# A change to a kernel

A Trainium2 kernel in Tile. Each change is traced through the code before it is run; then its result is given, and at the end why.

## The kernel

This version passes the check below.

~~~python
from contextlib import ExitStack
import concourse.bass as bass
import concourse.tile as tile
from concourse import mybir
from concourse.masks import make_identity
from concourse._compat import with_exitstack
FP = mybir.dt.float32
BF = mybir.dt.bfloat16
I32 = mybir.dt.int32
AF = mybir.ActivationFunctionType
OP = mybir.AluOpType
AX = mybir.AxisListType
EPS = 1.0e-5
P = 128
LIMIT = 2.0e17
NEG = -(2.0 ** 100)
@with_exitstack
def fast(ctx, tc, flag, x, adj, w0, a0, w1, a1, w2, a2, mlp1_w, mlp1_b, mlp2_w, mlp2_b,
         w_fc, a_fc, w_hand, a_hand, out):
    nc = tc.nc
    B, N, F = x.shape
    NT = N // P
    KF = F // P
    H = mlp1_w.shape[1]
    KH = H // P
    NH = a2.shape[0]
    D = F // NH
    NS = 4
    LEAD = 20
    const = ctx.enter_context(tc.tile_pool(name="const", bufs=1))
    work = ctx.enter_context(tc.tile_pool(name="work", bufs=2))
    psum = ctx.enter_context(tc.tile_pool(name="psum", bufs=1, space=bass.MemoryType.PSUM))
    def bank():
        return psum.tile([P, N], FP, tag="b", name="b", bufs=8)
    ident = const.tile([P, P], FP, name="ident")
    make_identity(nc, ident)
    neg_half = const.tile([P, NT], FP, name="neg_half")
    nc.vector.memset(neg_half, -0.5)
    minus1 = const.tile([P, 1], FP, name="minus1")
    nc.vector.memset(minus1, -1.0)
    seen = const.tile([P, 5 * B], FP, name="seen")
    def load_x(b):
        t = work.tile([P, NT, F], FP, tag="x", name="x", bufs=NS + 1)
        nc.sync.dma_start(t, x[b].rearrange("(t p) f -> p t f", p=P))
        return t
    xts = {b: load_x(b) for b in range(NS)}
    def load_a(a, alpha, name):
        ft = a.shape[0] // (2 * P)
        t = const.tile([P, ft, 3], FP, name=name)
        for s, c in ((0, 2), (1, 0)):
            nc.sync.dma_start(
                t[:, :, c:c + 1],
                a[s * ft * P:(s + 1) * ft * P, :].rearrange("(t p) o -> p t o", p=P),
            )
        nc.vector.tensor_scalar_mul(t[:, :, 1:2], t[:, :, 0:1], alpha - 1.0)
        nc.vector.tensor_scalar_mul(t[:, :, 2:3], t[:, :, 2:3], 1.0 - alpha)
        return t
    def project(dst, block, kt, a_cols):
        ft, n = a_cols.shape[1], a_cols.shape[2]
        for k in range(kt):
            p = bank()
            for f in range(ft):
                nc.tensor.transpose(p[:, f * P:(f + 1) * P], block(k, f), ident)
            wT = work.tile([P, N], FP, tag="y", name="wT", bufs=8)
            nc.scalar.copy(wT[:, :ft * P], p[:, :ft * P])
            q = bank()
            for f in range(ft):
                nc.tensor.matmul(
                    q[:, :n], wT[:, f * P:(f + 1) * P], a_cols[:, f, :], start=(f == 0), stop=(f == ft - 1)
                )
            d = dst(k)
            nc.vector.tensor_copy(d, q[:, :n] if len(d.shape) == 2 else q[:, :n].rearrange("p (h c) -> p h c", c=3))
    def load_w(w, a, alpha, name):
        kt, cols = w.shape[0] // P, w.shape[1]
        t = const.tile([P, kt, cols + 3], FP, name=name)
        wr = w.rearrange("(k p) f -> p k f", p=P)
        for c in range(0, cols, F):
            nc.sync.dma_start(t[:, :, c + (3 if c else 0):c + (3 if c else 0) + F], wr[:, :, c:c + F])
        a_cols = load_a(a, alpha, name + "a")
        def block(k, f):
            c = f * P + (3 if f * P >= F else 0)
            return t[:, k, c:c + P]
        project(lambda k: t[:, k, F:F + 3], block, kt, a_cols)
        return t
    W0 = load_w(w0, a0, 0.2, "W0")
    adj_sb = work.tile([P, NT, N], I32, tag="w", name="adj", bufs=5)
    nc.sync.dma_start(adj_sb, adj.rearrange("(t p) j -> p t j", p=P))
    pos = work.tile([P, NT, N], FP, tag="w", name="pos", bufs=5)
    nc.vector.tensor_scalar(pos, adj_sb, 0.0, None, op0=OP.is_gt)
    own = work.tile([P, NT, N], FP, tag="w", name="own", bufs=5)
    nc.gpsimd.affine_select(
        out=own, in_=pos, pattern=[[P, NT], [-1, N]], base=0, channel_multiplier=1,
        compare_op=OP.not_equal, fill=1.0,
    )
    maskT = const.tile([P, NT, N], BF, name="maskT")
    for j in range(NT):
        p = bank()
        for t in range(NT):
            nc.tensor.transpose(p[:, t * P:(t + 1) * P], own[:, t, j * P:(j + 1) * P], ident)
        nc.scalar.copy(maskT[:, j, :], p)
    differ = const.tile([P, 2], FP, name="differ")
    nc.vector.tensor_tensor(own, own, pos, op=OP.subtract)
    nc.vector.tensor_reduce(differ[:, 0:1], own, AX.XY, OP.max)
    nc.vector.tensor_scalar(own, adj_sb, 0.0, None, op0=OP.not_equal)
    nc.vector.tensor_tensor(own, own, pos, op=OP.subtract)
    nc.vector.tensor_reduce(differ[:, 1:2], own, AX.XY, OP.max)
    W1 = load_w(w1, a1, 0.01, "W1")
    CH = D + 3
    W2 = const.tile([P, KF, NH, CH], FP, name="W2")
    raw2 = work.tile([P, KF, F], FP, tag="y2", name="raw2", bufs=4)
    nc.sync.dma_start(raw2, w2.rearrange("(k p) f -> p k f", p=P))
    nc.vector.tensor_copy(W2[:, :, :, :D], raw2.rearrange("p k (h d) -> p k h d", d=D))
    A2 = const.tile([P, KF, NH * 3], FP, name="A2")
    nc.vector.memset(A2, 0.0)
    for h in range(NH):
        t, r = divmod(h * D, P)
        for s, c in ((0, 2), (1, 0)):
            nc.sync.dma_start(
                A2[r:r + D, t, h * 3 + c:h * 3 + c + 1],
                a2[h:h + 1, s * D:(s + 1) * D].rearrange("o d -> d o"),
            )
    A2v = A2.rearrange("p k (h c) -> p (k h) c", c=3)
    nc.vector.tensor_scalar_mul(A2v[:, :, 1:2], A2v[:, :, 0:1], -0.8)
    nc.vector.tensor_scalar_mul(A2v[:, :, 2:3], A2v[:, :, 2:3], 0.8)
    project(lambda k: W2[:, k, :, D:], lambda k, f: raw2[:, k, f * P:(f + 1) * P], KF, A2)
    WM1 = const.tile([P, KF, H], FP, name="WM1")
    nc.sync.dma_start(WM1, mlp1_w.rearrange("(k p) f -> p k f", p=P))
    WFC = load_w(w_fc, a_fc, 0.2, "WFC")
    WM2 = const.tile([P, KH, F], FP, name="WM2")
    nc.sync.dma_start(WM2, mlp2_w.rearrange("(k p) f -> p k f", p=P))
    WHA = load_w(w_hand, a_hand, 0.2, "WHA")
    b1 = const.tile([P, KH], FP, name="bias1")
    b2 = const.tile([P, KF], FP, name="bias2")
    with nc.allow_non_contiguous_dma(reason="bias vectors onto partitions"):
        nc.sync.dma_start(b1, mlp1_b.rearrange("(t p) -> p t", p=P))
        nc.sync.dma_start(b2, mlp2_b.rearrange("(t p) -> p t", p=P))
    def small(shape, name):
        return work.tile([P] + shape, FP, tag=name, name=name, bufs=2 * NS)
    def norm_t(xt):
        st = small([NT, 6], "st")
        mv = small([NT, 2], "mv")
        for t in range(NT):
            nc.vector.bn_stats(st[:, t, :], xt[:, t, :])
            nc.vector.bn_aggr(mv[:, t, :], st[:, t, :])
        rs = small([NT], "rs")
        nc.gpsimd.tensor_scalar_add(rs, mv[:, :, 1], EPS)
        nc.gpsimd.tensor_tensor(rs, rs, neg_half, OP.pow)
        yield
        xn = work.tile([P, NT, F], FP, tag="xn", name="xn", bufs=3)
        for t in range(NT):
            nc.vector.tensor_scalar(
                xn[:, t, :], xt[:, t, :], mv[:, t, 0:1], rs[:, t:t + 1], op0=OP.subtract, op1=OP.mult
            )
        yield
        hT = work.tile([P, KF, N], FP, tag="hT", name="hT", bufs=3)
        for k in range(KF):
            p = bank()
            for t in range(NT):
                nc.tensor.transpose(p[:, t * P:(t + 1) * P], xn[:, t, k * P:(k + 1) * P], ident)
            nc.scalar.activation(hT[:, k, :], p, AF.Relu)
        yield
        return hT
    noted = iter(range(5 * B))
    def note(e):
        c = next(noted)
        nc.vector.tensor_reduce(seen[:, c:c + 1], e, AX.XY, OP.max)
    def values(hT, w):
        v = work.tile([P, NT, F + 3], FP, tag="v", name="v", bufs=3)
        for t in range(NT):
            ps = bank()
            for k in range(KF):
                nc.tensor.matmul(
                    ps[:, :F + 3], hT[:, k, t * P:(t + 1) * P], w[:, k, :], start=(k == 0), stop=(k == KF - 1)
                )
            nc.scalar.activation(v[:, t, F:], ps[:, F:F + 3], AF.Exp)
            pj = v[:, t, F:F + 1]
            nc.scalar.activation(v[:, t, :F], ps[:, :F], AF.Copy, scale=pj)
            if t % 2:
                yield
        note(v[:, :, F:])
        return v
    def linear_t(inT, w, bias, name):
        kt, ft = inT.shape[1], w.shape[2] // P
        o = work.tile([P, ft, N], FP, tag=name, name=name, bufs=2)
        for f in range(ft):
            p = bank()
            for k in range(kt):
                nc.tensor.matmul(p, w[:, k, f * P:(f + 1) * P], inT[:, k, :], start=(k == 0), stop=(k == kt - 1))
            nc.scalar.activation(o[:, f, :], p, AF.Relu, bias=bias[:, f:f + 1])
            yield
        return o
    def weights(r_col, t_col, masked=True):
        r = bank()
        for t in range(NT):
            nc.tensor.transpose(r[:, t * P:(t + 1) * P], r_col(t).to_broadcast([P, P]), ident)
        wt = work.tile([P, NT, N], FP, tag="w", name="w", bufs=5)
        for j in range(NT):
            if masked:
                nc.vector.scalar_tensor_tensor(
                    wt[:, j, :], r, t_col(j), maskT[:, j, :], op0=OP.max, op1=OP.mult
                )
            else:
                nc.vector.tensor_scalar(wt[:, j, :], r, t_col(j), None, op0=OP.max)
        return wt
    def pair():
        return work.tile([P, 2, F], FP, tag="y", name="y", bufs=8)
    def aggregate(p, wt, t, rhs):
        for j in range(NT):
            nc.tensor.matmul(p, wt[:, j, t * P:(t + 1) * P], rhs(j), start=(j == 0), stop=(j == NT - 1))
    def reciprocal(den):
        r = small([1], "rden") if len(den.shape) == 2 else small([NH, 1], "rden4")
        nc.vector.reciprocal(r, den)
        return r
    def plain(hT, w):
        v = yield from values(hT, w)
        wt = weights(lambda t: v[:, t, F + 2:F + 3], lambda j: v[:, j, F + 1:F + 2])
        yield
        return v, wt
    def averages(v, wt, t):
        p = bank()
        aggregate(p[:, :F + 1], wt, t, lambda j: v[:, j, :F + 1])
        return p[:, :F], reciprocal(p[:, F:F + 1])
    def add_elu(xr, r, q):
        nc.vector.scalar_tensor_tensor(r, q, 1.0, r, op0=OP.min, op1=OP.add)
        nc.vector.scalar_tensor_tensor(xr, r, -1.0, xr, op0=OP.add, op1=OP.add)
    def elu2_plus1(r, q):
        nc.vector.tensor_scalar_min(q, q, 1.0)
        nc.scalar.activation(q, q, AF.Exp, bias=minus1)
        nc.gpsimd.tensor_tensor(r, r, q, op=OP.add)
    def layer0(xt):
        v, wt = yield from plain((yield from norm_t(xt)), W0)
        for t0 in range(0, NT, 2):
            r, q = pair(), pair()
            for i in range(2):
                p, rd = averages(v, wt, t0 + i)
                nc.scalar.activation(q[:, i, :], p, AF.Exp, scale=rd)
                nc.scalar.activation(r[:, i, :], p, AF.Relu, scale=rd)
            add_elu(xt[:, t0:t0 + 2, :], r, q)
            yield
    def layer1(xt):
        v, wt = yield from plain((yield from norm_t(xt)), W1)
        for t0 in range(0, NT, 2):
            r = pair()
            for i in range(2):
                p, rd = averages(v, wt, t0 + i)
                nc.scalar.activation(r[:, i, :], p, AF.Relu, scale=rd)
            xr = xt[:, t0:t0 + 2, :]
            nc.gpsimd.tensor_tensor(xr, xr, r, op=OP.add)
            yield
    def layer2(xt):
        hT = yield from norm_t(xt)
        v = work.tile([P, NT, NH, CH], FP, tag="v2", name="v2", bufs=2)
        for t in range(NT):
            ps = bank()
            for k in range(KF):
                nc.tensor.matmul(
                    ps[:, :NH * CH], hT[:, k, t * P:(t + 1) * P], W2[:, k, :, :], start=(k == 0), stop=(k == KF - 1)
                )
            pv = ps[:, :NH * CH].rearrange("p (h c) -> p h c", c=CH)
            nc.scalar.activation(v[:, t, :, D:], pv[:, :, D:], AF.Exp)
            nc.vector.tensor_tensor(
                v[:, t, :, :D], pv[:, :, :D], v[:, t, :, D:D + 1].to_broadcast([P, NH, D]), op=OP.mult
            )
            if t % 2:
                yield
        note(v.rearrange("p t h c -> p (t h) c")[:, :, D:])
        ys = [pair(), pair()]
        for h in range(NH):
            wt = weights(lambda t: v[:, t, h, D + 2:D + 3], lambda j: v[:, j, h, D + 1:D + 2])
            yield
            p = bank()
            for t in range(NT):
                aggregate(p[:, t * (D + 1):(t + 1) * (D + 1)], wt, t, lambda j: v[:, j, h, :D + 1])
            pv = p[:, :NT * (D + 1)].rearrange("p (t c) -> p t c", c=D + 1)
            r = reciprocal(pv[:, :, D:])
            for i in range(2):
                nc.vector.tensor_tensor(
                    ys[i][:, :, h * D:(h + 1) * D], pv[:, 2 * i:2 * i + 2, :D],
                    r[:, 2 * i:2 * i + 2, :].to_broadcast([P, 2, D]), op=OP.mult
                )
            yield
        for i in range(2):
            y, q = ys[i], pair()
            nc.scalar.activation(q, y, AF.Exp)
            nc.scalar.activation(y, y, AF.Relu)
            add_elu(xt[:, 2 * i:2 * i + 2, :], y, q)
        yield
    def layer3(xt):
        oT = yield from linear_t((yield from norm_t(xt)), WM1, b1, "oT")
        v = work.tile([P, NT, H + 3], FP, tag="v3", name="v3", bufs=2)
        for t in range(NT):
            ps = [bank(), bank()]
            for c, n in ((0, F + 3), (1, F)):
                for k in range(KH):
                    nc.tensor.matmul(
                        ps[c][:, :n], oT[:, k, t * P:(t + 1) * P], WFC[:, k, c * (F + 3):c * (F + 3) + n],
                        start=(k == 0), stop=(k == KH - 1),
                    )
            nc.scalar.activation(v[:, t, F:F + 3], ps[0][:, F:F + 3], AF.Exp)
            pj = v[:, t, F:F + 1]
            for c in range(2):
                nc.scalar.activation(
                    v[:, t, c * (F + 3):c * (F + 3) + F], ps[c][:, :F], AF.Copy, scale=pj
                )
            yield
        note(v[:, :, F:F + 3])
        wt = weights(lambda t: v[:, t, F + 2:F + 3], lambda j: v[:, j, F + 1:F + 2], masked=False)
        yield
        ys = []
        for t in range(NT):
            y, q = pair(), pair()
            for c, n in ((0, F + 1), (1, F)):
                ps = bank()
                aggregate(ps[:, :n], wt, t, lambda j: v[:, j, c * (F + 3):c * (F + 3) + n])
                if c == 0:
                    rd = reciprocal(ps[:, F:F + 1])
                nc.scalar.activation(q[:, c, :], ps[:, :F], AF.Exp, scale=rd)
                nc.scalar.activation(y[:, c, :], ps[:, :F], AF.Relu, scale=rd)
            elu2_plus1(y, q)
            ys.append(y)
            yield
        for f in range(KH):
            p = bank()
            for t in range(NT):
                nc.tensor.transpose(
                    p[:, t * P:(t + 1) * P], ys[t].rearrange("p a f -> p (a f)")[:, f * P:(f + 1) * P], ident
                )
            nc.vector.scalar_tensor_tensor(oT[:, f, :], p, -1.0, oT[:, f, :], op0=OP.add, op1=OP.add)
            if f % 2:
                yield
        rT = yield from linear_t(oT, WM2, b2, "rT")
        v, wt = yield from plain(rT, WHA)
        for t0 in range(0, NT, 2):
            y, q = pair(), pair()
            for i in range(2):
                p, rd = averages(v, wt, t0 + i)
                nc.scalar.activation(q[:, i, :], p, AF.Exp, scale=rd)
                nc.scalar.activation(y[:, i, :], p, AF.Relu, scale=rd)
            elu2_plus1(y, q)
            p = bank()
            for i in range(2):
                for k in range(KF):
                    nc.tensor.transpose(
                        p[:, (i * KF + k) * P:(i * KF + k + 1) * P], rT[:, k, (t0 + i) * P:(t0 + i + 1) * P], ident
                    )
            yf = y.rearrange("p a f -> p (a f)")
            nc.vector.scalar_tensor_tensor(yf, p, -1.0, yf, op0=OP.add, op1=OP.add)
            nc.scalar.activation(y, y, AF.Relu)
            xr = xt[:, t0:t0 + 2, :]
            nc.gpsimd.tensor_tensor(xr, xr, y, op=OP.add)
            yield
    def batch(b):
        xt = xts.pop(b)
        for layer in (layer0, layer1, layer2, layer3):
            if layer is layer3 and b + NS < B:
                xts[b + NS] = load_x(b + NS)
            yield from layer(xt)
        nc.sync.dma_start(out[b].rearrange("(t p) f -> p t f", p=P), xt)
    def stream(first):
        for b in range(first, B, NS):
            yield from batch(b)
    live = []
    for i in range(NS):
        live.append(stream(i))
        if i + 1 < NS:
            for _ in range(LEAD):
                for g in live:
                    next(g)
    while live:
        for g in list(live):
            if next(g, live) is live:
                live.remove(g)
    worst = const.tile([P, 3], FP, name="worst")
    nc.vector.tensor_reduce(worst[:, 0:1], seen, AX.X, OP.max)
    nc.vector.tensor_scalar(worst[:, 0:1], worst[:, 0:1], LIMIT, None, op0=OP.is_gt)
    nc.vector.tensor_copy(worst[:, 1:3], differ)
    bad = const.tile([P, 1], FP, name="bad")
    nc.vector.tensor_reduce(bad, worst, AX.X, OP.max)
    p = bank()
    nc.tensor.transpose(p[:1, :P], bad, ident)
    one = const.tile([1, 1], FP, name="one")
    nc.vector.tensor_reduce(one, p[:1, :P], AX.X, OP.max)
    nc.vector.tensor_scalar(flag, one, 0.5, None, op0=OP.is_gt)
@with_exitstack
def general(
    ctx: ExitStack,
    tc: tile.TileContext,
    x: bass.AP,
    adj: bass.AP,
    w0: bass.AP,
    a0: bass.AP,
    w1: bass.AP,
    a1: bass.AP,
    w2: bass.AP,
    a2: bass.AP,
    mlp1_w: bass.AP,
    mlp1_b: bass.AP,
    mlp2_w: bass.AP,
    mlp2_b: bass.AP,
    w_fc: bass.AP,
    a_fc: bass.AP,
    w_hand: bass.AP,
    a_hand: bass.AP,
    out: bass.AP,
):
    nc = tc.nc
    B, N, F = x.shape
    P = 128
    NT = N // P
    KF = F // P
    H = mlp1_w.shape[1]
    KH = H // P
    NH = a2.shape[0]
    D = F // NH
    NS = 1
    const = ctx.enter_context(tc.tile_pool(name="const", bufs=1))
    work = ctx.enter_context(tc.tile_pool(name="work", bufs=2))
    psum = ctx.enter_context(tc.tile_pool(name="psum", bufs=1, space=bass.MemoryType.PSUM))
    def bank_tr():
        return psum.tile([P, NT, P], FP, tag="tr", name="tr", bufs=4)
    def bank_mm():
        return psum.tile([P, N], FP, tag="mm", name="mm", bufs=2)
    def bank_av():
        return psum.tile([P, N], FP, tag="av", name="av", bufs=2)
    ident = const.tile([P, P], FP, name="ident")
    make_identity(nc, ident)
    neg_half = const.tile([P, NT], FP, name="neg_half")
    nc.vector.memset(neg_half, -0.5)
    minus1 = const.tile([P, 1], FP, name="minus1")
    nc.vector.memset(minus1, -1.0)
    adj_sb = work.tile([P, NT, N], I32, tag="u", name="adj", bufs=4)
    nc.sync.dma_start(adj_sb, adj.rearrange("(t p) j -> p t j", p=P))
    m_pos = const.tile([P, NT, N], BF, name="m_pos")
    nc.vector.tensor_scalar(m_pos, adj_sb, 0.0, NEG, op0=OP.is_le, op1=OP.mult)
    m_nz = const.tile([P, NT, N], BF, name="m_nz")
    nc.vector.tensor_scalar(m_nz, adj_sb, 0.0, NEG, op0=OP.is_equal, op1=OP.mult)
    m_self = const.tile([P, NT, N], BF, name="m_self")
    nc.gpsimd.affine_select(
        out=m_self, in_=m_pos, pattern=[[P, NT], [-1, N]], base=0, channel_multiplier=1,
        compare_op=OP.not_equal, fill=0.0,
    )
    row_nz = const.tile([P, NT], FP, name="row_nz")
    nc.vector.tensor_reduce(row_nz, m_nz, AX.X, OP.max)
    nc.vector.tensor_scalar(row_nz, row_nz, -0.5, None, op0=OP.is_gt)
    def load_w(w, name, extra):
        kt, cols = w.shape[0] // P, w.shape[1]
        t = const.tile([P, kt, cols + extra], FP, name=name)
        nc.sync.dma_start(t[:, :, :cols], w.rearrange("(k p) f -> p k f", p=P))
        return t
    def project(dst, wt, a_cols, cols):
        kt, ft, n = wt.shape[1], cols // P, dst.shape[2]
        for k in range(kt):
            p = bank_tr()
            for f in range(ft):
                nc.tensor.transpose(p[:, f, :], wt[:, k, f * P:(f + 1) * P], ident)
            wT = work.tile([P, NT, P], FP, tag="e", name="wT", bufs=4)
            nc.scalar.copy(wT[:, :ft, :], p[:, :ft, :])
            q = bank_mm()
            for f in range(ft):
                nc.tensor.matmul(q[:, :n], wT[:, f, :], a_cols[:, f, :], start=(f == 0), stop=(f == ft - 1))
            nc.vector.tensor_copy(dst[:, k, :], q[:, :n])
    def load_a(a, name):
        ft = a.shape[0] // (2 * P)
        t = const.tile([P, ft, 2], FP, name=name)
        for s in range(2):
            nc.sync.dma_start(
                t[:, :, s:s + 1],
                a[s * ft * P:(s + 1) * ft * P, :].rearrange("(t p) o -> p t o", p=P),
            )
        return t
    W0 = load_w(w0, "W0", 2)
    project(W0[:, :, F:], W0, load_a(a0, "A0"), F)
    W1 = load_w(w1, "W1", 2)
    project(W1[:, :, F:], W1, load_a(a1, "A1"), F)
    W2 = load_w(w2, "W2", 2 * NH)
    A2 = const.tile([P, KF, 2 * NH], FP, name="A2")
    nc.vector.memset(A2, 0.0)
    for h in range(NH):
        t, r = divmod(h * D, P)
        for s in range(2):
            nc.sync.dma_start(
                A2[r:r + D, t, s * NH + h:s * NH + h + 1],
                a2[h:h + 1, s * D:(s + 1) * D].rearrange("o d -> d o"),
            )
    project(W2[:, :, F:], W2, A2, F)
    WM1 = load_w(mlp1_w, "WM1", 0)
    WFC = load_w(w_fc, "WFC", 2)
    project(WFC[:, :, H:], WFC, load_a(a_fc, "AFC"), H)
    WM2 = load_w(mlp2_w, "WM2", 0)
    WHA = load_w(w_hand, "WHA", 2)
    project(WHA[:, :, F:], WHA, load_a(a_hand, "AHA"), F)
    b1 = const.tile([P, KH], FP, name="b1")
    b2 = const.tile([P, KF], FP, name="b2")
    with nc.allow_non_contiguous_dma(reason="bias vectors onto partitions"):
        nc.sync.dma_start(b1, mlp1_b.rearrange("(t p) -> p t", p=P))
        nc.sync.dma_start(b2, mlp2_b.rearrange("(t p) -> p t", p=P))
    def small(shape, name):
        return work.tile([P] + shape, FP, tag=name, name=name, bufs=4)
    def norm_t(xt):
        st = small([NT, 6], "st")
        mv = small([NT, 2], "mv")
        for t in range(NT):
            nc.vector.bn_stats(st[:, t, :], xt[:, t, :])
            nc.vector.bn_aggr(mv[:, t, :], st[:, t, :])
        ve = small([NT], "ve")
        nc.gpsimd.tensor_scalar_add(ve, mv[:, :, 1], EPS)
        rs = small([NT], "rs")
        nc.gpsimd.tensor_tensor(rs, ve, neg_half, OP.pow)
        yield
        xn = work.tile([P, NT, F], FP, tag="xn", name="xn")
        for t in range(NT):
            nc.vector.tensor_scalar(
                xn[:, t, :], xt[:, t, :], mv[:, t, 0:1], rs[:, t:t + 1], op0=OP.subtract, op1=OP.mult
            )
        hT = work.tile([P, KF, N], FP, tag="hT", name="hT")
        for k in range(KF):
            p = bank_tr()
            for t in range(NT):
                nc.tensor.transpose(p[:, t, :], xn[:, t, k * P:(k + 1) * P], ident)
            nc.scalar.activation(hT[:, k, :], p.rearrange("p t i -> p (t i)"), AF.Relu)
        yield
        return hT
    def linear(inT, w, cols):
        kt = inT.shape[1]
        hs = work.tile([P, NT, cols], FP, tag="hs", name="hs", bufs=NS)
        for t in range(NT):
            n = min(cols, N)
            p = bank_mm()
            for k in range(kt):
                nc.tensor.matmul(
                    p[:, :n], inT[:, k, t * P:(t + 1) * P], w[:, k, :n], start=(k == 0), stop=(k == kt - 1)
                )
            if t % 2 == 0:
                nc.scalar.copy(hs[:, t, :n], p[:, :n])
            else:
                nc.vector.tensor_copy(hs[:, t, :n], p[:, :n])
            yield
        if cols > N:
            r = cols - N
            p = bank_mm()
            for t in range(NT):
                for k in range(kt):
                    nc.tensor.matmul(
                        p[:, t * r:(t + 1) * r], inT[:, k, t * P:(t + 1) * P], w[:, k, N:],
                        start=(k == 0), stop=(k == kt - 1),
                    )
            nc.vector.tensor_copy(hs[:, :, N:], p[:, :NT * r].rearrange("p (t r) -> p t r", r=r))
        return hs
    def linear_t(inT, w, bias, name):
        kt, ft = inT.shape[1], w.shape[2] // P
        o = work.tile([P, ft, N], FP, tag=name, name=name, bufs=2)
        for f in range(ft):
            p = bank_mm()
            for k in range(kt):
                nc.tensor.matmul(p, w[:, k, f * P:(f + 1) * P], inT[:, k, :], start=(k == 0), stop=(k == kt - 1))
            nc.scalar.activation(o[:, f, :], p, AF.Relu, bias=bias[:, f:f + 1])
            yield
        return o
    def logits(hs, i_col, j_col, alpha, mask):
        s_i = hs[:, :, i_col]
        p = bank_tr()
        for t in range(NT):
            nc.tensor.transpose(p[:, t, :], hs[:, t, j_col:j_col + 1].to_broadcast([P, P]), ident)
        sj = work.tile([P, N], FP, tag="sj", name="sj", bufs=3)
        nc.scalar.copy(sj, p.rearrange("p t i -> p (t i)"))
        yield
        asi = small([NT], "asi")
        nc.vector.tensor_scalar_mul(asi, s_i, alpha)
        nz = small([NT], "nz")
        nm = small([NT], "nm")
        if mask is None:
            mx = small([1], "mx1")
            nc.vector.tensor_reduce(mx, sj, AX.X, OP.max)
            nc.vector.tensor_scalar(nz, s_i, mx, -1.0, op0=OP.add, op1=OP.mult)
            rows = [sj] * NT
            u = work.tile([P, NT, N], FP, tag="u", name="w", bufs=4)
        else:
            u = work.tile([P, NT, N], FP, tag="u", name="u", bufs=4)
            for t in range(NT):
                nc.gpsimd.tensor_add(u[:, t, :], sj, mask[:, t, :])
            mx = small([NT], "mx")
            nc.vector.tensor_reduce(mx, u, AX.X, OP.max)
            nc.vector.scalar_tensor_tensor(nz, mx, -1.0, s_i, op0=OP.mult, op1=OP.subtract)
            rows = [u[:, t, :] for t in range(NT)]
        nc.vector.scalar_tensor_tensor(nm, nz, alpha, nz, op0=OP.mult, op1=OP.min)
        yield
        return rows, u, asi, nm
    def weights(hs, i_col, alpha, rows, w, asi, nm):
        den = small([NT], "den")
        for t in range(NT):
            e = work.tile([P, N], FP, tag="e", name="e", bufs=4)
            nc.scalar.activation(e, rows[t], AF.Identity, bias=asi[:, t:t + 1], scale=alpha)
            nc.vector.scalar_tensor_tensor(e, rows[t], hs[:, t, i_col:i_col + 1], e, op0=OP.add, op1=OP.max)
            nc.scalar.activation(w[:, t, :], e, AF.Exp, bias=nm[:, t:t + 1], accum_out=den[:, t:t + 1])
            if t % 2:
                yield
        rden = small([NT], "rden")
        nc.vector.reciprocal(rden, den)
        wT = work.tile([P, NT, N], FP, tag="wT", name="wT")
        for j in range(NT):
            p = bank_tr()
            for t in range(NT):
                nc.tensor.transpose(p[:, t, :], w[:, t, j * P:(j + 1) * P], ident)
            src = p.rearrange("p t i -> p (t i)")
            if j % 2 == 0:
                nc.vector.tensor_copy(wT[:, j, :], src)
            else:
                nc.scalar.copy(wT[:, j, :], src)
            if j % 2:
                yield
        return wT, rden
    def attention(hs, i_col, j_col, alpha, mask):
        lg = yield from logits(hs, i_col, j_col, alpha, mask)
        return (yield from weights(hs, i_col, alpha, *lg))
    def aggregate(p, wT, hs, t, c0, c1):
        for j in range(NT):
            nc.tensor.matmul(
                p, wT[:, j, t * P:(t + 1) * P], hs[:, j, c0:c1], start=(j == 0), stop=(j == NT - 1)
            )
    def ytile():
        return work.tile([P, N], FP, tag="y", name="y", bufs=8)
    def etile():
        return work.tile([P, N], FP, tag="el", name="el", bufs=3)
    def elu_plus1(y, twice):
        q = etile()
        nc.vector.tensor_scalar_min(q, y, 0.0)
        nc.scalar.activation(q, q, AF.Exp)
        if twice:
            nc.scalar.activation(q, q, AF.Exp, bias=minus1)
        nc.vector.scalar_tensor_tensor(y, y, 0.0, q, op0=OP.max, op1=OP.add)
    TP = N // F
    def averages(wT, rden, hs, t0):
        p = bank_av()
        for i in range(TP):
            aggregate(p[:, i * F:(i + 1) * F], wT, hs, t0 + i, 0, F)
        y = ytile()
        for i in range(TP):
            s = rden[:, t0 + i:t0 + i + 1]
            nc.vector.tensor_scalar_mul(y[:, i * F:(i + 1) * F], p[:, i * F:(i + 1) * F], s)
        return y
    def rows_of(xt, t0):
        return xt[:, t0:t0 + TP, :].rearrange("p t f -> p (t f)")
    def layer0(xt):
        hs = yield from linear((yield from norm_t(xt)), W0, F + 2)
        wT, rden = yield from attention(hs, F, F + 1, 0.2, m_self)
        for t0 in range(0, NT, TP):
            y = averages(wT, rden, hs, t0)
            elu_plus1(y, False)
            xr = rows_of(xt, t0)
            nc.vector.scalar_tensor_tensor(xr, y, -1.0, xr, op0=OP.add, op1=OP.add)
            yield
    def layer1(xt):
        hs = yield from linear((yield from norm_t(xt)), W1, F + 2)
        wT, rden = yield from attention(hs, F, F + 1, 0.01, m_nz)
        for t0 in range(0, NT, TP):
            y = averages(wT, rden, hs, t0)
            xr = rows_of(xt, t0)
            nc.vector.scalar_tensor_tensor(xr, y, 0.0, xr, op0=OP.max, op1=OP.add)
            yield
    def layer2(xt):
        hs = yield from linear((yield from norm_t(xt)), W2, F + 2 * NH)
        ys = [ytile() for _ in range(0, NT, TP)]
        ahead = yield from logits(hs, F, F + NH, 0.2, m_nz)
        for h in range(NH):
            lg = ahead
            if h + 1 < NH:
                ahead = yield from logits(hs, F + h + 1, F + NH + h + 1, 0.2, m_nz)
            wT, rden = yield from weights(hs, F + h, 0.2, *lg)
            rz = small([NT], "rz")
            nc.vector.tensor_mul(rz, rden, row_nz)
            p = bank_av()
            for t in range(NT):
                aggregate(p[:, t * D:(t + 1) * D], wT, hs, t, h * D, (h + 1) * D)
            for i, y in enumerate(ys):
                t0 = i * TP
                nc.vector.tensor_mul(
                    y.rearrange("p (t f) -> p t f", f=F)[:, :, h * D:(h + 1) * D],
                    p[:, t0 * D:(t0 + TP) * D].rearrange("p (t d) -> p t d", d=D),
                    rz[:, t0:t0 + TP].unsqueeze(2).to_broadcast([P, TP, D]),
                )
            yield
        for i, y in enumerate(ys):
            elu_plus1(y, False)
            xr = rows_of(xt, i * TP)
            nc.vector.scalar_tensor_tensor(xr, y, -1.0, xr, op0=OP.add, op1=OP.add)
            yield
    def layer3(xt):
        oT = yield from linear_t((yield from norm_t(xt)), WM1, b1, "oT")
        hs = yield from linear(oT, WFC, H + 2)
        wT, rden = yield from attention(hs, H, H + 1, 0.2, None)
        ys = []
        for t in range(NT):
            p = bank_av()
            aggregate(p, wT, hs, t, 0, H)
            y = ytile()
            nc.vector.tensor_scalar_mul(y, p, rden[:, t:t + 1])
            elu_plus1(y, True)
            ys.append(y)
            yield
        for f in range(KH):
            p = bank_tr()
            for t in range(NT):
                nc.tensor.transpose(p[:, t, :], ys[t][:, f * P:(f + 1) * P], ident)
            nc.vector.scalar_tensor_tensor(
                oT[:, f, :], p.rearrange("p t i -> p (t i)"), -1.0, oT[:, f, :], op0=OP.add, op1=OP.add
            )
        yield
        rT = yield from linear_t(oT, WM2, b2, "rT")
        hs = yield from linear(rT, WHA, F + 2)
        wT, rden = yield from attention(hs, F, F + 1, 0.2, m_pos)
        for t0 in range(0, NT, TP):
            y = averages(wT, rden, hs, t0)
            elu_plus1(y, True)
            p = bank_tr()
            pf = p.rearrange("p t i -> p (t i)")
            for i in range(TP):
                for k in range(KF):
                    nc.tensor.transpose(
                        p[:, i * KF + k, :], rT[:, k, (t0 + i) * P:(t0 + i + 1) * P], ident
                    )
            nc.vector.scalar_tensor_tensor(y, pf, -1.0, y, op0=OP.add, op1=OP.add)
            xr = rows_of(xt, t0)
            nc.vector.scalar_tensor_tensor(xr, y, 0.0, xr, op0=OP.max, op1=OP.add)
            yield
    with tc.For_i(0, B, 1) as b:
        xt = work.tile([P, NT, F], FP, tag="x", name="x", bufs=1)
        nc.sync.dma_start(xt, x[bass.ds(b, 1)].rearrange("b (t p) f -> p (b t) f", p=P))
        for layer in (layer0, layer1, layer2, layer3):
            for _ in layer(xt):
                pass
        nc.sync.dma_start(out[bass.ds(b, 1)].rearrange("b (t p) f -> p (b t) f", p=P), xt)
@with_exitstack
def kernel_body(ctx: ExitStack, tc: tile.TileContext, *args):
    nc = tc.nc
    keep = ctx.enter_context(tc.tile_pool(name="keep", bufs=1))
    flag = keep.tile([1, 1], I32, name="flag")
    fast(tc, flag, *args)
    bad = nc.values_load(flag[0:1, 0:1], min_val=0, max_val=1)
    with tc.If(bad > 0):
        general(tc, *args)
_INS = [
    "x", "adj", "L0_gnn_W", "L0_gnn_a", "L1_gnn_W", "L1_gnn_a", "L2_gnn_W", "L2_gnn_a",
    "L3_gnn_mlp1_w", "L3_gnn_mlp1_b", "L3_gnn_mlp2_w", "L3_gnn_mlp2_b",
    "L3_gnn_W_fc", "L3_gnn_a_fc", "L3_gnn_W_hand", "L3_gnn_a_hand",
]
def kernel(**inputs):
    import numpy as _np
    import concourse.bacc as _bacc
    from concourse.bass_utils import run_bass_kernel_spmd as _run
    nc = _bacc.Bacc("TRN2", target_bir_lowering=False, num_devices=1)
    arrays, args = {}, []
    for name in _INS:
        a = _np.ascontiguousarray(inputs[name])
        arrays[f"in_{name}_dram"] = a
        args.append(
            nc.dram_tensor(f"in_{name}_dram", a.shape, mybir.dt.from_np(a.dtype), kind="ExternalInput").ap()
        )
    args.append(nc.dram_tensor("out_0_dram", arrays["in_x_dram"].shape, FP, kind="ExternalOutput").ap())
    with tile.TileContext(nc) as tc:
        kernel_body(tc, *args)
    r = _run(nc, [arrays], core_ids=[0])
    return r.results[0]["out_0_dram"]
~~~

## The check

Each version is built for the chip and then run in the instruction-level simulator with its race detector on. The run must end, and the outputs must be finite and agree with the reference within bounds. A version can fail by a data race, a semaphore race, a deadlock, NaN or inf, wrong values, a read of memory that it has not written, or a refusal by the build. The simulator fills memory that was never written with NaN and refuses most reads of bytes that still belong to an earlier tile. Tile gives a tile its slot at its first write; tiles of one tag take their slots in the order in which the code first writes them, while other ready work may be reordered; a deadlock over slots is found when the kernel is built.

## Change 1, to the kernel above

~~~diff
--- before.py
+++ after.py
@@ -30,6 +30,7 @@
     const = ctx.enter_context(tc.tile_pool(name="const", bufs=1))
     work = ctx.enter_context(tc.tile_pool(name="work", bufs=2))
     psum = ctx.enter_context(tc.tile_pool(name="psum", bufs=1, space=bass.MemoryType.PSUM))
+    dram = ctx.enter_context(tc.tile_pool(name="dram", bufs=1, space=bass.MemoryType.DRAM))
     def bank():
         return psum.tile([P, N], FP, tag="b", name="b", bufs=8)
     ident = const.tile([P, P], FP, name="ident")
@@ -61,7 +62,7 @@
             p = bank()
             for f in range(ft):
                 nc.tensor.transpose(p[:, f * P:(f + 1) * P], block(k, f), ident)
-            wT = work.tile([P, N], FP, tag="y", name="wT", bufs=8)
+            wT = work.tile([P, N], FP, tag="y", name="wT", bufs=6)
             nc.scalar.copy(wT[:, :ft * P], p[:, :ft * P])
             q = bank()
             for f in range(ft):
@@ -83,11 +84,11 @@
         project(lambda k: t[:, k, F:F + 3], block, kt, a_cols)
         return t
     W0 = load_w(w0, a0, 0.2, "W0")
-    adj_sb = work.tile([P, NT, N], I32, tag="w", name="adj", bufs=5)
+    adj_sb = work.tile([P, NT, N], I32, tag="w", name="adj", bufs=4)
     nc.sync.dma_start(adj_sb, adj.rearrange("(t p) j -> p t j", p=P))
-    pos = work.tile([P, NT, N], FP, tag="w", name="pos", bufs=5)
+    pos = work.tile([P, NT, N], FP, tag="w", name="pos", bufs=4)
     nc.vector.tensor_scalar(pos, adj_sb, 0.0, None, op0=OP.is_gt)
-    own = work.tile([P, NT, N], FP, tag="w", name="own", bufs=5)
+    own = work.tile([P, NT, N], FP, tag="w", name="own", bufs=4)
     nc.gpsimd.affine_select(
         out=own, in_=pos, pattern=[[P, NT], [-1, N]], base=0, channel_multiplier=1,
         compare_op=OP.not_equal, fill=1.0,
@@ -107,7 +108,7 @@
     W1 = load_w(w1, a1, 0.01, "W1")
     CH = D + 3
     W2 = const.tile([P, KF, NH, CH], FP, name="W2")
-    raw2 = work.tile([P, KF, F], FP, tag="y2", name="raw2", bufs=4)
+    raw2 = work.tile([P, KF, F], FP, tag="hT", name="raw2", bufs=3)
     nc.sync.dma_start(raw2, w2.rearrange("(k p) f -> p k f", p=P))
     nc.vector.tensor_copy(W2[:, :, :, :D], raw2.rearrange("p k (h d) -> p k h d", d=D))
     A2 = const.tile([P, KF, NH * 3], FP, name="A2")
@@ -189,11 +190,17 @@
             nc.scalar.activation(o[:, f, :], p, AF.Relu, bias=bias[:, f:f + 1])
             yield
         return o
-    def weights(r_col, t_col, masked=True):
-        r = bank()
-        for t in range(NT):
-            nc.tensor.transpose(r[:, t * P:(t + 1) * P], r_col(t).to_broadcast([P, P]), ident)
-        wt = work.tile([P, NT, N], FP, tag="w", name="w", bufs=5)
+    def spread(cols):
+        n = cols.shape[1]
+        row = dram.tile([n, NT, P], FP, tag=f"row{n}", name=f"row{n}", bufs=NS)
+        with nc.allow_non_contiguous_dma(reason="a column into a row"):
+            for h in range(n):
+                nc.sync.dma_start(row[h].rearrange("t p -> p t"), cols[:, h, :])
+        return row
+    def weights(row, t_col, masked=True):
+        r = work.tile([P, N], FP, tag="r", name="r", bufs=6)
+        nc.sync.dma_start(r, row.rearrange("t p -> (t p)").partition_broadcast(P))
+        wt = work.tile([P, NT, N], FP, tag="w", name="w", bufs=4)
         for j in range(NT):
             if masked:
                 nc.vector.scalar_tensor_tensor(
@@ -202,8 +209,8 @@
             else:
                 nc.vector.tensor_scalar(wt[:, j, :], r, t_col(j), None, op0=OP.max)
         return wt
-    def pair():
-        return work.tile([P, 2, F], FP, tag="y", name="y", bufs=8)
+    def pair(tag="y"):
+        return work.tile([P, 2, F], FP, tag=tag, name=tag, bufs=6 if tag == "y" else 3)
     def aggregate(p, wt, t, rhs):
         for j in range(NT):
             nc.tensor.matmul(p, wt[:, j, t * P:(t + 1) * P], rhs(j), start=(j == 0), stop=(j == NT - 1))
@@ -213,7 +220,9 @@
         return r
     def plain(hT, w):
         v = yield from values(hT, w)
-        wt = weights(lambda t: v[:, t, F + 2:F + 3], lambda j: v[:, j, F + 1:F + 2])
+        r = spread(v[:, :, F + 2:F + 3].rearrange("p t o -> p o t"))
+        yield
+        wt = weights(r[0], lambda j: v[:, j, F + 1:F + 2])
         yield
         return v, wt
     def averages(v, wt, t):
@@ -230,7 +239,7 @@
     def layer0(xt):
         v, wt = yield from plain((yield from norm_t(xt)), W0)
         for t0 in range(0, NT, 2):
-            r, q = pair(), pair()
+            r, q = pair(), pair("q")
             for i in range(2):
                 p, rd = averages(v, wt, t0 + i)
                 nc.scalar.activation(q[:, i, :], p, AF.Exp, scale=rd)
@@ -264,9 +273,11 @@
             if t % 2:
                 yield
         note(v.rearrange("p t h c -> p (t h) c")[:, :, D:])
+        rows = spread(v[:, :, :, D + 2].rearrange("p t h -> p h t"))
+        yield
         ys = [pair(), pair()]
         for h in range(NH):
-            wt = weights(lambda t: v[:, t, h, D + 2:D + 3], lambda j: v[:, j, h, D + 1:D + 2])
+            wt = weights(rows[h], lambda j: v[:, j, h, D + 1:D + 2])
             yield
             p = bank()
             for t in range(NT):
@@ -280,7 +291,7 @@
                 )
             yield
         for i in range(2):
-            y, q = ys[i], pair()
+            y, q = ys[i], pair("q")
             nc.scalar.activation(q, y, AF.Exp)
             nc.scalar.activation(y, y, AF.Relu)
             add_elu(xt[:, 2 * i:2 * i + 2, :], y, q)
@@ -304,11 +315,12 @@
                 )
             yield
         note(v[:, :, F:F + 3])
-        wt = weights(lambda t: v[:, t, F + 2:F + 3], lambda j: v[:, j, F + 1:F + 2], masked=False)
-        yield
-        ys = []
-        for t in range(NT):
-            y, q = pair(), pair()
+        r = spread(v[:, :, F + 2:F + 3].rearrange("p t o -> p o t"))
+        yield
+        wt = weights(r[0], lambda j: v[:, j, F + 1:F + 2], masked=False)
+        yield
+        for t in range(NT):
+            y, q = pair(), pair("q")
             for c, n in ((0, F + 1), (1, F)):
                 ps = bank()
                 aggregate(ps[:, :n], wt, t, lambda j: v[:, j, c * (F + 3):c * (F + 3) + n])
@@ -317,21 +329,20 @@
                 nc.scalar.activation(q[:, c, :], ps[:, :F], AF.Exp, scale=rd)
                 nc.scalar.activation(y[:, c, :], ps[:, :F], AF.Relu, scale=rd)
             elu2_plus1(y, q)
-            ys.append(y)
-            yield
-        for f in range(KH):
             p = bank()
-            for t in range(NT):
+            for f in range(KH):
                 nc.tensor.transpose(
-                    p[:, t * P:(t + 1) * P], ys[t].rearrange("p a f -> p (a f)")[:, f * P:(f + 1) * P], ident
-                )
-            nc.vector.scalar_tensor_tensor(oT[:, f, :], p, -1.0, oT[:, f, :], op0=OP.add, op1=OP.add)
-            if f % 2:
-                yield
+                    p[:, f * P:(f + 1) * P], y.rearrange("p a f -> p (a f)")[:, f * P:(f + 1) * P], ident
+                )
+            o = oT[:, :, t * P:(t + 1) * P]
+            nc.vector.scalar_tensor_tensor(
+                o, p.rearrange("p (f c) -> p f c", c=P), -1.0, o, op0=OP.add, op1=OP.add
+            )
+            yield
         rT = yield from linear_t(oT, WM2, b2, "rT")
         v, wt = yield from plain(rT, WHA)
         for t0 in range(0, NT, 2):
-            y, q = pair(), pair()
+            y, q = pair(), pair("q")
             for i in range(2):
                 p, rd = averages(v, wt, t0 + i)
                 nc.scalar.activation(q[:, i, :], p, AF.Exp, scale=rd)
~~~

### Trace

1. Hunks in order.
   - A `dram` pool in DRAM is added.
   - `wT` in tag "y" goes from 8 to 6 bufs.
   - Tag "w" goes from 5 to 4 bufs.
   - `raw2` moves from tag "y2" to tag "hT" (3 bufs).
   - `spread` writes columns to a DRAM tile, tag `row{n}`, 4 bufs.
   - `weights` fills an SBUF tile `r` (tag "r", 6 bufs) by DMA instead of transposing into a PSUM bank.
   - `pair` takes a tag: "y" with 6 bufs, "q" with 3.
   - `plain`, `layer2` and `layer3` call `spread` and gain a yield. Layers 0, 2 and 3 take `q` from tag "q".
   - `layer3` transposes each `y` at once instead of keeping four in `ys`.

2. Shapes. `layer3` places `i * KF + k` blocks in one bank and transposes `NT` blocks into `[P, N]`. Together with `general`'s `TP = N // F`, this fits N=512, F=256, H=512, so NT=4, KF=2, KH=4. NH is not printed; 4 (D=64) is used below and 8 is checked as well.

3. Does the row hold the values the transpose gave? The old bank had `r[m, t*P+i] = col(t)[i]`. The new write is `row[h].rearrange("t p -> p t")` from `cols[:, h, :]`, so row[h, t, p] = v[p, t, col]. The read `row.rearrange("t p -> (t p)").partition_broadcast(P)` puts element t*128+p on every partition. For t=0, p=0 that is index 0; for t=2, p=5 it is 261; for t=3, p=127 it is 511. The values are identical.

4. Are the DMA operands legal? The source is [128, 4], partitions in dim 0, and later steps stay within the row of `v`. The destination is DRAM with a 128-element step, each element named once, inside `allow_non_contiguous_dma`. It has 512 single-element runs, 32 per engine over 16 engines, well below the 65,535 limit that the Trainium skill's DMA page gives. The broadcast repeats only its source, which that page allows. In `layer2`, `v[:, :, :, D + 2]` is [P, NT, NH], rearranged to [P, NH, NT], so n=NH and `rows[h]` is [NT, P]. Every h is written by `for h in range(n)`.

5. Could the read from DRAM overtake the write? Both go through `nc.sync`, and the same DMA page says two DMAs on one queue are not ordered without a completion wait. Here `row` is a pool tile: its writes and reads are tile accesses, so a read-after-write edge gets a semaphore. The accesses name the tile itself, not a raw tensor. Closed by `row = dram.tile(...)`.

6. VectorE operands in `weights`. `r` and `maskT` both start at partition 0, as does the scalar column, so no quadrant differs. `r` in SBUF needs no bank. The unmasked `tensor_scalar` is likewise legal.

7. Yields per batch. norm_t gives 3, values 2, spread 1, weights 1, averages 2, so layers 0 and 1 take 9 each. layer2 takes 3+2+1+8+1 = 15. layer3 takes 3+4+4+1+1+4+2+4+2 = 25. The total is 58. Leads of 20 put streams at p, p-20, p-40 and p-60, which modulo 58 are p, p-20, p+18 and p-2.

8. Tag "y", 6 slots: do the held `ys` exhaust it? They are first written in call 26 and last read in call 33. Only streams 0 and 3 overlap there: 4 tiles. A third stream adds one transient `r` or `y`, for 5. In layer3 the four-tile list `ys` is gone, so each `y` ends in its own call. If NH=8 the window is about 15 calls, still below the lead of 20, and again two streams overlap. Six slots suffice.

9. Tag "w", 4 slots. The prologue keeps `adj`, `pos` and `own`: 3. Each stream holds one `wt`: layer0 calls 7-9, layer2 pairs 25-26 and so on, layer3 46-50 and 56-58. Head h's tile has its last read before head h+1's is written. Four streams need at most 4.

10. Tag "v", 3 slots, each tile now held one call longer: calls 4-9, 13-18, 53-58. At p=15 to 18, stream 0, stream 3 (13-16) and stream 1 (53-56) hold one each, while stream 2 is at 33-36 and holds none. That is exactly 3. Around p=55 to 58, stream 2 is at 15-18 and stream 1 at 35-38: again 3. No position gives 4. With NH=8 (period 66), p=15 to 18 has streams 0 and 1 inside and stream 2 near 41-44, so at most 3 as well.

11. Remaining held tags. `hT` is live in calls 3-5, 12-14, 21-23, 36-40; the crossings at p=23 and p=41 give at most 3. `v2` (22-32), `v3` (41-50), `oT` (37-52) and `rT` (51-58) are each shorter than 18 calls, so only streams 0 and 3 overlap: 2 of 2. "r" and "q" live within one call. `row1` lives two calls and `row4` about eight.

12. Tag "x" with 5 slots: the load for b=5 is issued while x0 to x4 are live. It waits for the store of `out[0]`, which does not need that load. Other ready work may go ahead of the blocked load, so no cycle forms. The new `spread` DMAs are ready work of the same sort.

13. `raw2` in "hT": 2 KiB in a 4 KiB slot. It is written by DMA, read by the copy into `W2` and by `project`, all before any `hT`. Nothing else used "y2".

14. layer3's new transpose: p[:, f*128+c] = y[c, f*128+partition]. The output `oT[:, :, t*P:(t+1)*P]` is [P, 4, 128], matching `p.rearrange("p (f c) -> p f c", c=P)`. Over t=0..3 all 512 columns are updated once, before `linear_t(oT, WM2, ...)`. The earlier reads of `oT` for `v` come first in program order, so the in-place write is tracked. One bank holds 4×128 fp32, transposes overwrite, and the only PSUM input of that VectorE instruction is `p`.

15. Space per partition: "y2" -8 KiB, "y" -4, "w" -8, "r" +12, "q" +6, a net -2 KiB.

16. Weighing. No fault survives. The riskiest new access is the DRAM round trip read by `nc.sync.dma_start(r, ...)`. It is closed by `row` being a pool tile whose accesses are tracked. Next is tag "v" at exactly 3 of 3. The forecast is that the version should pass.

Verdict before the run: it passes the check (chance of passing: 83 in 100).

### Result

The version passed the check.

## Why change 1 passed

A near version deadlocked:

~~~text
DeadlockException: Deadlock detected!
Tile x_3297 (needed by I-3298, InstDMACopy from kernel.py::45) is waiting for a slot of tag 'x' (without tag= or offset=, a tile's tag is its name) of pool 'work' (bufs=5); all of that tag's slots are held by x_1458, x_2330, x_3266, x_838, x_86.
Tile y_4003 (needed by I-4013, InstActivation from kernel.py::331) is waiting for a slot of tag 'y' (without tag= or offset=, a tile's tag is its name) of pool 'work' (bufs=8); all of that tag's slots are held by y_3731, y_3732, y_3791, y_3826, y_3847, y_3911, y_3932, y_3982.
[cut]
~~~

From that version to this one:

~~~diff
--- before.py
+++ after.py
@@ -63,5 +63,5 @@
             for f in range(ft):
                 nc.tensor.transpose(p[:, f * P:(f + 1) * P], block(k, f), ident)
-            wT = work.tile([P, N], FP, tag="y", name="wT", bufs=8)
+            wT = work.tile([P, N], FP, tag="y", name="wT", bufs=6)
             nc.scalar.copy(wT[:, :ft * P], p[:, :ft * P])
             q = bank()
@@ -211,5 +211,5 @@
         return wt
     def pair(tag="y"):
-        return work.tile([P, 2, F], FP, tag=tag, name=tag, bufs=8 if tag == "y" else 3)
+        return work.tile([P, 2, F], FP, tag=tag, name=tag, bufs=6 if tag == "y" else 3)
     def aggregate(p, wt, t, rhs):
         for j in range(NT):
@@ -320,5 +320,4 @@
         wt = weights(r[0], lambda j: v[:, j, F + 1:F + 2], masked=False)
         yield
-        ys = []
         for t in range(NT):
             y, q = pair(), pair("q")
@@ -331,15 +330,14 @@
                 nc.scalar.activation(y[:, c, :], ps[:, :F], AF.Relu, scale=rd)
             elu2_plus1(y, q)
-            ys.append(y)
-            yield
-        for f in range(KH):
             p = bank()
-            for t in range(NT):
+            for f in range(KH):
                 nc.tensor.transpose(
-                    p[:, t * P:(t + 1) * P], ys[t].rearrange("p a f -> p (a f)")[:, f * P:(f + 1) * P], ident
-                )
-            nc.vector.scalar_tensor_tensor(oT[:, f, :], p, -1.0, oT[:, f, :], op0=OP.add, op1=OP.add)
-            if f % 2:
-                yield
+                    p[:, f * P:(f + 1) * P], y.rearrange("p a f -> p (a f)")[:, f * P:(f + 1) * P], ident
+                )
+            o = oT[:, :, t * P:(t + 1) * P]
+            nc.vector.scalar_tensor_tensor(
+                o, p.rearrange("p (f c) -> p f c", c=P), -1.0, o, op0=OP.add, op1=OP.add
+            )
+            yield
         rT = yield from linear_t(oT, WM2, b2, "rT")
         v, wt = yield from plain(rT, WHA)
~~~

The weakest place is tag "y" in `layer3`. In the near version `ys.append(y)` kept four `y` tiles per stream, and no bank `p` of transposes could be complete before the fourth `y` was written, since each `f` reads every `ys[t]`. With its extra two yields per batch (60 for NH=4, against three leads of 20), streams 0 and 3 reach that loop together and want eight tiles. The list shows `y_3731` and `y_3732`, adjacent ids, likely the `ys = [pair(), pair()]` of a stream still in `layer2`. Ten tiles are wanted from `bufs=8`.

`y_4003`, needed by an InstActivation, therefore gets no slot, and the holders cannot reach their last reads. The blocked `x_3297` is likely a consequence: five batches hold "x", and none can store. The rest of the cycle is cut.

Here each `y` is transposed in the call that makes it: `p[:, f * P:(f + 1) * P], y.rearrange("p a f -> p (a f)")[:, f * P:(f + 1) * P], ident`, followed by the add into `oT[:, :, t * P:(t + 1) * P]`. In `layer3` the last read of a `y` no longer depends on a later `y`, and the pass shows that six slots suffice. The rule comes from the code and the message.

On a chip. No chip run of this version is shown, and a pass in the simulator leaves that open.

The trace in hindsight. The forecast was right. Step 8 decided it, by noting that the four-tile `ys` list is gone from `layer3`. Its count is false: "A third stream adds one transient `r` or `y`, for 5". At p=29, stream 0 is at call 29 and stream 3 at 27, holding four; stream 1 at call 9 (`layer0`) and stream 2 at 47 (`layer3`) each add one. The total is 6 of 6. It still fits, because the transients end in their own call. The pass settles the doubts over slots in "v", "y" and "x". NH=4 was assumed in steps 2 and 7 to 11.

To carry over. When a change shrinks a tag's slots, list tiles held across yields and count every stream at each phase, transients included. Check that no holder's last read depends on a further tile of the same tag, unless the tag has slots for all the tiles wanted together.
